# A change to a kernel

A Trainium2 kernel in Tile. Each change is traced through the code before it is run; then its result is given, and at the end why.

## The inputs

From the reference program:

~~~python
kernel_name = 'mk_gnn_ffn_d1_gnn_r16_0bcf02'
def setup_inputs(seed: int=0):
    np.random.seed(seed)
    _w = jnp.asarray
    def _rec_inputs():
        import jax
        import jax.numpy as jnp
        _gk = jax.random.key(seed)
        x = -0.0002117 + 1 * jax.random.normal(jax.random.fold_in(_gk, 1), (6250, 256), jnp.float32)
        _s = jax.random.randint(jax.random.fold_in(_gk, 2), (50000,), 0, 6250, jnp.int32)
        _d = jax.random.randint(jax.random.fold_in(_gk, 3), (50000,), 0, 6250, jnp.int32)
        _loop = jnp.arange(6250, dtype=jnp.int32)
        src = jnp.concatenate([_s, _d, _loop])
        dst = jnp.concatenate([_d, _s, _loop])
        _o = jnp.argsort(dst, stable=True)
        src = src[_o]
        dst = dst[_o]
        return (x, src, dst)
    x, src, dst = _rec_inputs()
    def _L0_gnn_setup():
        import jax, jax.numpy as jnp
        import numpy as np
        N_NODES = 6250
        N_EDGES = 100000
        IN_FEATS = 256
        OUT_FEATS = 256
        key = jax.random.key(seed)
        k1, k2, k3, k4, k5, k6 = jax.random.split(key, 6)
        h = jax.random.normal(k1, (N_NODES, IN_FEATS), dtype=jnp.float32)
        norm = jax.random.uniform(k2, (N_NODES, 1), dtype=jnp.float32)
        W = jax.random.normal(k3, (OUT_FEATS, IN_FEATS), dtype=jnp.float32) * (1.0 / np.sqrt(IN_FEATS))
        b = jax.random.normal(k4, (OUT_FEATS,), dtype=jnp.float32) * 0.01
        src = jax.random.randint(k5, (N_EDGES,), 0, N_NODES, dtype=jnp.int32)
        dst = jax.random.randint(k6, (N_EDGES,), 0, N_NODES, dtype=jnp.int32)
        return {'h': h, 'norm': norm, 'W': W, 'b': b, 'src': src, 'dst': dst}
    _L0_gnn_all = _L0_gnn_setup()
    _L0_gnn_in = {k: v for k, v in _L0_gnn_all.items() if k in ('W', 'b')}
    del _L0_gnn_all
    def _L0_ffn_setup():
        import jax, jax.numpy as jnp
        import numpy as np
        B, S, D, H, E, K = (8, 512, 256, 1024, 8, 2)
        key = jax.random.key(seed)
        ks = jax.random.split(key, 7)
        s_in = 1.0 / np.sqrt(D)
        s_hid = 1.0 / np.sqrt(H)
        return {'x': jax.random.normal(ks[0], (B, S, D), dtype=jnp.float32), 'Wg': jax.random.uniform(ks[1], (E, D), jnp.float32, -s_in, s_in), 'bg': jax.random.uniform(ks[2], (E,), jnp.float32, -s_in, s_in), 'W1': jax.random.uniform(ks[3], (E, H, D), jnp.float32, -s_in, s_in), 'b1': jax.random.uniform(ks[4], (E, H), jnp.float32, -s_in, s_in), 'W2': jax.random.uniform(ks[5], (E, D, H), jnp.float32, -s_hid, s_hid), 'b2': jax.random.uniform(ks[6], (E, D), jnp.float32, -s_hid, s_hid)}
    _L0_ffn_all = _L0_ffn_setup()
    _L0_ffn_in = {k: v for k, v in _L0_ffn_all.items() if k in ('Wg', 'bg', 'W1', 'b1', 'W2', 'b2')}
    del _L0_ffn_all
    return {'x': x, 'src': src, 'dst': dst, 'L0_gnn_W': _L0_gnn_in['W'], 'L0_gnn_b': _L0_gnn_in['b'], 'L0_ffn_Wg': _L0_ffn_in['Wg'], 'L0_ffn_bg': _L0_ffn_in['bg'], 'L0_ffn_W1': _L0_ffn_in['W1'], 'L0_ffn_b1': _L0_ffn_in['b1'], 'L0_ffn_W2': _L0_ffn_in['W2'], 'L0_ffn_b2': _L0_ffn_in['b2']}
~~~

## The kernel

This version passes the check below. Parts that the changes do not touch are left out, as marked.

~~~python
from contextlib import ExitStack
import concourse.bass as bass
import concourse.tile as tile
from concourse import mybir
from concourse._compat import with_exitstack
F32 = mybir.dt.float32
BF16 = mybir.dt.bfloat16
F16 = mybir.dt.float16
I32 = mybir.dt.int32
U32 = mybir.dt.uint32
SP = mybir.EngineType.SP
ACT = mybir.EngineType.Activation
AF = mybir.ActivationFunctionType
OP = mybir.AluOpType
PSUM = bass.MemoryType.PSUM
DRAM = bass.MemoryType.DRAM
P = 128
N = 6250
NT = 49
NP = NT * P
LAST = N - (NT - 1) * P
D = 256
E = 106250
NC = 831
PADS = NC * P - E
NE = 8
H = 1024
HB = H // P
EPS = 1e-5
FT = 256
CAP = 27 * FT
# ... lines 32 to 41 stand in the diff
SPREAD = 4.0
AHEAD = 6
UP = 2.0 ** 11
MASKS = 6
ROWS = 24
HC = 64
GROUP = 7
# ... lines 49 to 56 stand in the diff
ANY_HC = 16
ANY_LAG = 8
ANY_STEPS = (2 * N + NE * (FT - 1)) // FT
def ranges():
    found = []
    for c in range(NC):
        def off(n):
            q = n / N
            return SPREAD * (1.0 + (1e5 * q * (1.0 - q)) ** 0.5) if 0 < n < N else 0.0
        lo = next(n for n in range(N) if 17 * (n + 1) + off(n + 1) > c * P)
        hi = max(n for n in range(lo, min(N, lo + 400)) if 17 * n - off(n) <= c * P + P - 1)
        found.append((lo, hi))
    return found
def windows():
    found = []
    for c, (lo, hi) in enumerate(ranges()):
        if not found or hi >= found[-1][0] + P:
            found.append((min(lo // Q * Q, NP - P), []))
        assert found[-1][0] <= lo and hi < found[-1][0] + P
        found[-1][1].append(c)
    assert all(a[0] < b[0] for a, b in zip(found, found[1:])) and found[-1][0] % P == 0
    return found
WINDOWS = windows()
# ... lines 80 to 86 stand in the diff
        t, p = divmod(n0, P)
        n = min({0: 128, 64: 64}.get(p, 32), n1 - n0)
        parts.append((t, p, p + n))
        n0 += n
    return parts
class Shared:
    pass
def root(nc, pool, y, v, shape):
    r = pool.tile(shape, F32, name="rs")
    nc.scalar.activation(r, v, AF.Sqrt)
    nc.vector.reciprocal(y, r)
    s = pool.tile(shape, F32, name="rs2")
    nc.vector.tensor_mul(s, y, y)
    nc.vector.tensor_mul(s, s, v)
    nc.vector.tensor_scalar(s, s, -0.5, 1.5, op0=OP.mult, op1=OP.add)
    nc.vector.tensor_mul(y, y, s)
@with_exitstack
def in_order(ctx: ExitStack, tc: tile.TileContext, g: Shared):
    nc = tc.nc
    dram = ctx.enter_context(tc.tile_pool(name="fdram", bufs=1, space=DRAM))
    table = dram.tile([NP, 2 * D], F16, name="ftable")
    hq = dram.tile([NE * P, CAP, 2], F32, name="fhq")
    yq = dram.tile([P + USUAL * FT, D], F32, name="fyq")
    with (tc.manual_schedule(), tc.tile_pool(name="fdeg", bufs=2) as deg,
          tc.tile_pool(name="fdegp", bufs=1, space=PSUM) as degp):
        zero = deg.tile([P, FT * D // P], F32, name="zero", bufs=1)
        nc.gpsimd.memset(zero, 0.0)
        for e in range(NE):
            nc.gpsimd.dma_start(hq[e * P:(e + 1) * P, 0:FT, :].rearrange("p n k -> p (n k)"), zero)
        nc.gpsimd.dma_start(yq[0:P, :], zero[:, :D])
        rel = deg.tile([P, NC], I32, name="rel", bufs=1)
        nc.vector.tensor_copy(rel, g.rel)
        part2 = deg.tile([P, NC], I32, name="part2", bufs=1)
        nc.vector.tensor_scalar(part2, rel, 15, None, op0=OP.bitwise_and)
        lo = deg.tile([P, NC], BF16, name="lo", bufs=1)
        nc.vector.tensor_copy(lo, part2)
        part = deg.tile([P, NC], I32, name="part", bufs=1)
        nc.vector.tensor_scalar(part, rel, 4, None, op0=OP.arith_shift_right)
        hi = deg.tile([P, NC], BF16, name="hi", bufs=1)
        nc.vector.tensor_copy(hi, part)
        sixteen, blank, fold = g.sixteen, g.blank, g.fold
        st = deg.tile([P, NT, 6], F32, name="st", bufs=1)
        seen = 0
        counts = {}
        c16 = deg.tile([16, 2, NT, 8], F16, name="c16", bufs=1)
        cut = deg.tile([P, 2, NT], F32, name="cut", bufs=1)
        def look(n):
            nonlocal seen
            for t in range(seen, min(seen + n, NT)):
                nc.vector.bn_stats(st[:, t, :], g.xr[:, t, :])
            seen = min(seen + n, NT)
        def tally(c0, n):
            ol = deg.tile([P, 16, HC], BF16, name="ol")
            nc.vector.tensor_tensor(ol[:, :, :n], sixteen[:, :, :n],
                                    lo[:, None, c0:c0 + n].to_broadcast([P, 16, n]), op=OP.is_equal)
            oh = deg.tile([P, 8, HC], BF16, name="oh")
            nc.vector.tensor_tensor(oh[:, :, :n], sixteen[:, :8, :n],
                                    hi[:, None, c0:c0 + n].to_broadcast([P, 8, n]), op=OP.is_equal)
            for i in range(n):
                first = BASE[c0 + i] // 16
                u = first
                while u < first + 8:
                    k = u // (GROUP * 8)
                    v = min(first + 8, (k + 1) * GROUP * 8)
                    if k not in counts:
                        counts[k] = degp.tile([16, GROUP * 8], F32, name="count", bufs=2)
                        nc.tensor.matmul(counts[k], blank[:, 0:16], blank, start=True, stop=False)
                    nc.tensor.matmul(counts[k][:, u - k * GROUP * 8:v - k * GROUP * 8],
                                     ol[:, :, i], oh[:, u - first:v - first, i],
                                     start=False, stop=(c0 + i == FINAL[k * GROUP + GROUP - 1]))
                    u = v
        def counted(k):
            t0, t1 = k * GROUP, (k + 1) * GROUP
            count = counts.pop(k).rearrange("l (t h) -> l t h", h=8)
            nc.vector.tensor_copy(c16[:, 0, t0:t1, :], count)
            nc.vector.tensor_sub(c16[:, 1, t0:t1, :], count, c16[:, 0, t0:t1, :])
        pds, cols = {}, {}
        def degrees(k0, k1):
            t0, t1 = k0 * GROUP, k1 * GROUP
            pds[k0] = degp.tile([P, t1 - t0], F32, name="pd")
# ... lines 167 to 200 left out
        def scaled(k):
# ... lines 202 to 211 left out
            nc.scalar.activation(tab[k][:, :, 0:D], hf[k], AF.Copy)
# ... lines 213 to 219 left out
        sets = list(SETS)
        waiting = []
# ... lines 222 to 235 left out
        for c0 in range(0, NC, HC):
# ... lines 237 to 242 left out
            while FINAL[tallied * GROUP + GROUP - 1] < c0:
# ... lines 244 to 257 left out
    wts = ctx.enter_context(tc.tile_pool(name="fwts", bufs=3))
    keep = ctx.enter_context(tc.tile_pool(name="fkeep", bufs=1))
    work = ctx.enter_context(tc.tile_pool(name="fwork", bufs=2))
    psp = ctx.enter_context(tc.tile_pool(name="fpsp", bufs=2, space=PSUM))
# ... lines 262 to 269 left out
    below = keep.tile([P, P], BF16, name="below")
    nc.vector.tensor_scalar(below, g.jp, 0.0, None, op0=OP.is_gt)
    every = keep.tile([P, P], BF16, name="every")
    nc.vector.memset(every, 1.0)
# ... lines 274 to 277 left out
    at = keep.tile([P, NT, 2], F32, name="at")
# ... lines 279 to 281 left out
    for step, t1 in DONE:
        nc.vector.memset(bounds[:, t0:t1, :], float(P + (step + 1) * FT))
# ... lines 284 to 288 left out
    filled = keep.tile([P, NE], F32, name="filled")
    nc.vector.tensor_copy(filled, head)
# ... lines 291 to 298 left out
    most = keep.tile([P, NE], F32, name="most")
    nc.vector.memset(most, 0.0)
    zero = keep.tile([P, FT * D // P], F32, name="zero")
# ... lines 302 to 304 left out
    h2s, slots, columns_of = {}, {}, {}
# ... lines 306 to 309 left out
    def gather(c):
        rows[c] = rowpool.tile([P, 2 * D], F16, name="rows")
        nc.gpsimd.indirect_dma_start(
            out=rows[c], out_offset=None, in_=table[:, :],
            in_offset=bass.IndirectOffsetOnAxis(ap=g.src[:, c:c + 1], axis=0))
# ... lines 315 to 318 left out
    def add_up(c):
        w = WINDOW[c]
        chunks = WINDOWS[w][1]
        if c == chunks[0]:
            sums[w] = psp.tile([P, 2 * D], F32, name="ps")
        nc.tensor.matmul(sums[w], masks.pop(c), rows.pop(c), start=(c == chunks[0]), stop=(c == chunks[-1]))
    def centre():
        part = keep.tile([P, P], F32, name="part")
        nc.vector.memset(part, 1.0 / D)
        pm = psp.tile([P, D], F32, name="pt", bufs=1)
# ... lines 329 to 333 left out
        turned = psp.tile([P, 2, FT], F32, name="px", bufs=1)
# ... lines 335 to 337 left out
        gwT = work.tile([P, 2, FT], F32, name="turned", bufs=1)
        nc.scalar.activation(gwT, turned, AF.Copy)
        for k in range(2):
            pw = psp.tile([P, NE], F32, name="ph")
# ... lines 342 to 344 left out
        pw = psp.tile([P, NE], F32, name="ph")
# ... lines 346 to 348 left out
    def inputs_turned(t0, t1):
        turned = psp.tile([P, 2, FT], F32, name="px", bufs=1)
# ... lines 351 to 354 left out
        xT = work.tile([P, 2, FT], F32, name="turned", bufs=1)
        nc.scalar.activation(xT[:, :, :(t1 - t0) * P], turned[:, :, :(t1 - t0) * P], AF.Copy)
        turned_inputs[t0] = xT
    def inputs_scored(t0, t1):
        xT = turned_inputs.pop(t0)
        for t in range(t0, t1):
            px = psp.tile([P, NE], F32, name="ph")
            for k in range(2):
                nc.tensor.matmul(px, xT[:, k, (t - t0) * P:(t - t0 + 1) * P], wg[:, k, :],
                                 start=(k == 0), stop=(k == 1))
            nc.scalar.activation(xg[:, t, :], px, AF.Copy)
    def clear_results():
        for step in range(USUAL - SHORT, USUAL):
            r0 = P + step * FT + P
            nc.sync.dma_start(yq[r0:r0 + FT - P, :], zero[:, :D])
    kept = {w: (WINDOWS[w - 1][0] % P, WINDOWS[w][0] - WINDOWS[w - 1][0]) for w in range(1, len(WINDOWS))}
    keeps = {}
    for j, key in enumerate(sorted(set(kept.values()))):
        keeps[key] = keep.tile([P, 1], F32, name=f"keep{j}")
        nc.gpsimd.memset(keeps[key], 1.0)
        for t, p0, p1 in pieces(key[0], key[0] + key[1]):
            nc.gpsimd.memset(keeps[key][p0:p1, :], 0.0)
    whole, turned_sums, turned_inputs = {}, {}, {}
    rolled = None
    placed = known = sent = 0
    def join(w):
        nonlocal rolled
        n0 = WINDOWS[w][0]
        n1 = WINDOWS[w + 1][0] if w + 1 < len(WINDOWS) else NP
        ps = sums.pop(w)
        new = work.tile([P, D], F32, name="rolled", bufs=3)
        if w:
            nc.vector.scalar_tensor_tensor(new, rolled, keeps[kept[w]], ps[:, 0:D], op0=OP.mult, op1=OP.add)
        else:
            nc.vector.tensor_copy(new, ps[:, 0:D])
        nc.vector.tensor_add(new, ps[:, D:2 * D], new)
        rolled = new
        for t, p0, p1 in pieces(n0, n1):
            if p0 == 0:
                whole[t] = work.tile([P, D], F32, name="whole")
            nc.scalar.activation(whole[t][p0:p1, :], new[p0:p1, :], AF.Copy)
    def turn_sum(t):
        pt = psp.tile([P, 2, P], F32, name="pt", bufs=1)
        u = whole.pop(t)
        for k in range(2):
            nc.tensor.transpose(pt[:, k, :], u[:, k * P:(k + 1) * P], g.ident)
        uT = work.tile([P, 2, P], F32, name="uT")
        nc.scalar.activation(uT, pt, AF.Copy)
        turned_sums[t] = uT
    def linear(t):
        uT = turned_sums.pop(t)
        pl = psp.tile([P, D + NE], F32, name="pt", bufs=1)
        for k in range(2):
            nc.tensor.matmul(pl, uT[:, k, :], gw[:, k, :], start=(k == 0), stop=(k == 1))
        turned_sums[t] = pl
    def route(t):
        nonlocal placed, known, sent
        xt = g.xr[:, t, :]
        pl = turned_sums.pop(t)
        nc.vector.scalar_tensor_tensor(xt, pl[:, :D], g.norm[:, t:t + 1], xt, op0=OP.mult, op1=OP.add)
        score = work.tile([P, NE], F32, name="score")
        nc.vector.scalar_tensor_tensor(score, pl[:, D:], g.norm[:, t:t + 1], xg[:, t, :], op0=OP.mult, op1=OP.add)
        yield
        st = work.tile([P, 6], F32, name="st")
        nc.vector.bn_stats(st, xt)
        mv = work.tile([P, 2], F32, name="mv")
        nc.vector.bn_aggr(mv, st)
        v = work.tile([P, 1], F32, name="v")
        nc.vector.tensor_scalar(v, mv[:, 1:2], EPS, None, op0=OP.add)
        yield
        half = work.tile([P, 1], I32, name="rh")
        nc.vector.tensor_scalar(half, v.bitcast(I32), 1, None, op0=OP.arith_shift_right)
        guess = work.tile([P, 1], I32, name="ry")
        nc.vector.tensor_scalar(guess, half, -1.0, float(0x5f3759df), op0=OP.mult, op1=OP.add)
        rstd = guess.bitcast(F32)
        vh = work.tile([P, 1], F32, name="rv")
        nc.vector.tensor_scalar(vh, v, -0.5, None, op0=OP.mult)
        r = work.tile([P, 1], F32, name="rs")
        for i in range(3):
            if i == 1:
                yield
            nc.vector.tensor_scalar(r, rstd, rstd, vh, op0=OP.mult, op1=OP.mult)
            nc.vector.tensor_scalar(rstd, r, 1.5, rstd, op0=OP.add, op1=OP.mult)
        yield
        nc.vector.scalar_tensor_tensor(score, minus, mv[:, 0:1], score, op0=OP.mult, op1=OP.add)
        sc = work.tile([P, NE], F32, name="sc")
        nc.vector.scalar_tensor_tensor(sc, score, rstd, bgs, op0=OP.mult, op1=OP.add)
        mx = work.tile([P, NE], F32, name="mx")
        nc.vector.max(mx, sc)
        ix = work.tile([P, NE], U32, name="ix")
        nc.vector.max_index(ix, mx, sc)
        ixf = work.tile([P, 2], F32, name="ixf")
        nc.vector.tensor_copy(ixf, ix[:, 0:2])
        yield
        sel = work.tile([P, 2, NE], F32, name="sel")
        for j in range(2):
# ... lines 451 to 459 stand in the diff
            nc.vector.tensor_scalar(front, front, valid, None, op0=OP.mult)
        ex = work.tile([P, 1], F32, name="ex")
        nc.vector.tensor_sub(ex, mx[:, 1:2], mx[:, 0:1])
        nc.scalar.activation(ex, ex, AF.Exp)
        yield
        for _ in range(LATE[t]):
# ... lines 466 to 477 stand in the diff
        nc.vector.reciprocal(pr[:, 0:1], pr[:, 1:2])
        nc.vector.tensor_mul(pr[:, 1:2], ex, pr[:, 0:1])
        col = work.tile([1, 2, NE], I32, name="col")
        nc.vector.tensor_sub(col[:, 0], filled[0:1, :], head[0:1, :])
        columns_of[t] = col
# ... lines 483 to 497 stand in the diff
        slots[t] = work.tile([P, 2 * P], F32, name="slots", bufs=1)
        nc.vector.tensor_scalar(slots[t], g.places, slotf[:, 0:1], None, op0=OP.is_equal)
        nc.vector.scalar_tensor_tensor(slots[t], g.places, slotf[:, 1:2], slots[t], op0=OP.is_equal, op1=OP.add)
        yield
        sort(t)
        yield
        posf = pos[:, t, :]
        for j in range(2):
            nc.vector.scalar_tensor_tensor(scr, sel[:, j], 1.0, place, op0=OP.mult, op1=OP.mult,
                                           accum_out=posf[:, j:j + 1])
        if t == NT - 1:
            nc.vector.tensor_scalar(posf, posf, dump, None, op0=OP.add)
        nc.vector.tensor_scalar(at[:, t, :], posf, float(LATER), None, op0=OP.add)
        if t == NT - 1:
            nc.vector.tensor_scalar(at[:, t, :], at[:, t, :], valid, None, op0=OP.mult)
        known += 1
        send(t)
        sent += 1
    def sort(t):
        px = psp.tile([P, 2, 2 * P], F32, name="px", bufs=1)
        for k in range(2):
            nc.tensor.matmul(px[:, k, :], h2s[t][:, k * P:(k + 1) * P], slots[t], start=True, stop=True)
        nc.scalar.activation(ordered[:, 0:2 * P, :].rearrange("p n k -> p k n"), px, AF.Copy)
    def send(t):
        col = columns_of.pop(t)
        why = "a queue never holds more than all nodes, nor a tile more than two rows for each"
        to = nc.values_load_multi_w_load_instructions(
            col[:, 0], engines=(SP,), min_val=0, max_val=CAP - SLOTS, skip_runtime_bounds_check_because=why)[1]
        of = nc.values_load_multi_w_load_instructions(
            col[:, 1], engines=(SP,), min_val=0, max_val=2 * P, skip_runtime_bounds_check_because=why)[1]
        for e in range(NE):
            nc.sync.dma_start(hq[e * P:(e + 1) * P, bass.ds(to[e], SLOTS), :], ordered[:, bass.ds(of[e], SLOTS), :])
    steps = {}
    def rows_of(step):
        return P if USUAL - SHORT <= step < USUAL else FT
    def choose(step):
        n = rows_of(step)
        seen = placed
        left = work.tile([P, NE], F32, name="left")
        nc.vector.tensor_sub(left, filled, taken)
        lm = work.tile([P, NE], F32, name="lm")
        nc.vector.max(lm, left)
        li = work.tile([P, NE], U32, name="li")
        nc.vector.max_index(li, lm, left)
        lf = work.tile([P, 1], F32, name="lf")
        nc.vector.tensor_copy(lf, li[:, 0:1])
        yield
        which = work.tile([P, NE], F32, name="which")
        nc.vector.tensor_scalar(which, g.col_f[:, :NE], lf, None, op0=OP.is_equal)
        upto = work.tile([P, NE], F32, name="upto")
        nc.vector.scalar_tensor_tensor(upto, taken, float(n), filled, op0=OP.add, op1=OP.min)
        assert seen == placed
        first = work.tile([P, NE], F32, name="first")
        nc.vector.scalar_tensor_tensor(first, upto, -float(n), head, op0=OP.add, op1=OP.max)
        yield
        of = work.tile([P, 3], F32, name="of")
        scr = work.tile([P, NE], F32, name="scr")
        for i, v in enumerate((first, taken, upto)):
            nc.vector.scalar_tensor_tensor(scr, which, 1.0, v, op0=OP.mult, op1=OP.mult, accum_out=of[:, i:i + 1])
        go = work.tile([P, 2], I32, name="go", bufs=5)
        nc.vector.tensor_scalar(go[:, 0:1], lf, float(P), None, op0=OP.mult)
        nc.vector.scalar_tensor_tensor(go[:, 1:2], lf, -float(CAP), of[:, 0:1], op0=OP.mult, op1=OP.add)
        steps[step] = dict(go=go, known=seen)
        yield
        more = work.tile([P, NE], F32, name="more")
        nc.vector.tensor_sub(more, upto, taken)
        nc.vector.tensor_mul(more, more, which)
        nc.vector.tensor_add(taken, taken, more)
        assert known >= seen
        to = work.tile([P, 1], F32, name="to")
        nc.vector.tensor_scalar(to, of[:, 0:1], -1.0, float(P + step * FT - LATER), op0=OP.mult, op1=OP.add)
        mine = work.tile([P, NT, 2], F32, name="mine")
        nc.vector.tensor_scalar(mine, pos, of[:, 1:2], None, op0=OP.is_ge)
        nc.vector.scalar_tensor_tensor(mine, pos, of[:, 2:3], mine, op0=OP.is_lt, op1=OP.mult)
        nc.vector.scalar_tensor_tensor(at, mine, to, at, op0=OP.mult, op1=OP.add)
    def load_first(step):
        f = steps[step]
        f["we"] = nc.values_load(f["go"][0:1, 0:1], engines=(SP,), min_val=0, max_val=(NE - 1) * P)
        f["w1"] = wts.tile([P, W1C], F32, name="w1")
        nc.sync.dma_start(f["w1"], g.W1[bass.ds(f["we"], P), :])
    def load_rows(step):
# ... lines 579 to 587 stand in the diff
        nc.sync.dma_start(f["w2"], g.W2[bass.ds(f["we"], P), :])
    def fetch(step):
        for _ in choose(step):
            yield
            if step in steps and "w1" not in steps[step]:
                load_first(step)
        while sent < steps[step]["known"]:
# ... lines 595 to 600 stand in the diff
        n = rows_of(step)
        if b == 0:
            f["hid"] = work.tile([P, HB, FT], F32, name="hid")
        if b % 2 == 0:
# ... lines 605 to 611 stand in the diff
                nc.scalar.activation(f["hid"][:, b - 1 + i, :n], ph[:, i, :n], AF.Relu,
                                     bias=w1[:, 2 * H + b - 1 + i:2 * H + b + i])
    def down(step, i):
        f = steps[step]
        a = i // 4
        if i % 4 == 0:
            f["py"] = psp.tile([P, D], F32, name="py")
        for b in (2 * (i % 4), 2 * (i % 4) + 1):
            nc.tensor.matmul(f["py"], f["hid"][:, b, a * P:(a + 1) * P], f["w2"][:, b * D:(b + 1) * D],
                             start=(b == 0), stop=(b == HB - 1))
        if i % 4 == 3:
            y = work.tile([P, D], F32, name="y", bufs=4)
            nc.vector.tensor_add(y, f["py"], f["w2"][:, HB * D:])
            r0 = P + step * FT + a * P
            w = nc.sync.dma_start(yq[r0:r0 + P, :], y)
            free_order(w, reads, "results are written once, and read once written")
            writes.append((step, w))
        if i == 4 * rows_of(step) // P - 1:
            del steps[step]
    tasks = {}
    def plan_at(s, fn, *args):
        tasks.setdefault(s, []).append((fn, args))
    def run(parts):
        for _ in parts:
            pass
    def in_parts(s, fn, *args):
        def part(s):
            if next(parts, True) is None:
                tasks.setdefault(s + 1, []).insert(0, (part, (s + 1,)))
        parts = fn(*args)
        plan_at(s, part, s)
    earliest = {}
    for t in range(NT):
        s = FINAL[t] + 1
        plan_at(s + 4, turn_sum, t)
        plan_at(s + 7, linear, t)
        in_parts(s + 8, route, t)
# ... lines 649 to 655 stand in the diff
    for t in range(0, NT, 2):
        plan_at(4 + t // 2 * 3, inputs_turned, t, min(t + 2, NT))
        plan_at(6 + t // 2 * 3, inputs_scored, t, min(t + 2, NT))
    plan_at(30, clear_results)
# ... lines 660 to 666 stand in the diff
    def read_back(pool, where, t, j, upto=USUAL - 1):
        yb = pool.tile([P, D], F32, name="yb", bufs=12)
        r = nc.gpsimd.indirect_dma_start(
            out=yb, out_offset=None, in_=yq[0:P + (upto + 1) * FT, :],
            in_offset=bass.IndirectOffsetOnAxis(ap=where[:, t, j:j + 1], axis=0))
        free_order(r, [w for step, w in writes if step > upto], "rows of later steps aren't read")
        reads.append(r)
        return t, j, yb
    def add_in(t, j, yb):
        nc.vector.scalar_tensor_tensor(g.xr[:, t, :], yb, prob[:, t, j:j + 1], g.xr[:, t, :],
                                       op0=OP.mult, op1=OP.add)
    def store(t0, t1, engine=None):
        engine = engine or nc.scalar
        full = min(t1, NT - 1)
        if full > t0:
            engine.dma_start(g.out[t0 * P:full * P, :].rearrange("(t p) d -> p t d", p=P), g.xr[:, t0:full, :])
# ... lines 683 to 690 stand in the diff
            up(step, cur)
        else:
            down(step, cur - HB)
        cur += 1
        if cur == HB + 4 * rows_of(step) // P:
            done += 1
            cur = 0
    with tc.manual_schedule():
        with rowp as rowpool:
            for c in range(AHEAD):
                gather(c)
            for c in range(MASKS):
                mask(c)
            for s in range(NC):
                if s + AHEAD < NC:
                    gather(s + AHEAD)
                if s + MASKS < NC:
                    mask(s + MASKS)
                add_up(s)
                for fn, args in tasks.pop(s, []):
                    fn(*args)
                next_piece(s)
                if s % 4 == 0 and earliest.get(done + 1, NC) <= s:
                    next_piece(s)
        with tc.tile_pool(name="ftail", bufs=2) as pool:
            s = NC
            pend = []
            plan = list(DONE)
            got = asked = allowed = stored = 0
            latest = 0
            since = {}
            def take():
                nonlocal got, stored
                t, j, yb = pend.pop(0)[1]
                add_in(t, j, yb)
                got += 1
                if got == 2 * stored + 11:
                    store(stored, stored + 4, nc.gpsimd)
                    stored += 4
            while done < USUAL or tasks or len(plan) > 1 or asked < 2 * allowed or pend:
                for fn, args in tasks.pop(s, []):
                    fn(*args)
                if s > all_sent:
                    if chosen < min(USUAL, done + 4):
                        run(choose(chosen))
                        chosen += 1
                    if loaded2 < min(loaded1, done + 3):
                        load_second(loaded2)
                        loaded2 += 1
                    if loaded1 < min(chosen, done + (cur >= HB) + 3):
                        load_first(loaded1)
                        load_rows(loaded1)
                        loaded1 += 1
                was = done
                next_piece(s)
                if done > was:
                    since[was] = s
                if len(plan) > 1 and done > plan[0][0] and s >= since.get(plan[0][0], 0) + 6 \
                        and asked == 2 * allowed:
                    step, t1 = plan.pop(0)
                    results(allowed, t1, float(P + (step + 1) * FT))
                    allowed = t1
                    latest = step
                if asked < 2 * allowed and s % (4 if s > all_sent else 2):
                    pend.append((s, read_back(pool, rowat, asked // 2, asked % 2, latest)))
                    asked += 1
                if pend and (done == USUAL or len(pend) > 10 or s >= pend[0][0] + 8):
                    take()
                s += 1
            results(allowed, NT, float(P + USUAL * FT))
            late = work.tile([P, NT, 2], F32, name="late", bufs=1)
            missed = work.tile([P, 2], F32, name="missed")
            nc.vector.tensor_tensor(late, at, bounds, op=OP.is_ge)
            nc.vector.tensor_reduce(missed[:, 0:1], late, op=OP.add, axis=mybir.AxisListType.XY)
            nc.vector.tensor_reduce(missed[:, 1:2], most, op=OP.max, axis=mybir.AxisListType.X)
            nc.vector.tensor_scalar(missed[:, 1:2], missed[:, 1:2], float(SLOTS), None, op0=OP.is_gt)
            nc.vector.tensor_add(missed[:, 0:1], missed[:, 0:1], missed[:, 1:2])
            nc.vector.tensor_add(missed[:, 0:1], missed[:, 0:1], g.outside)
            ones = work.tile([P, 1], F32, name="ones")
            nc.vector.memset(ones, 1.0)
            pm = psp.tile([1, 1], F32, name="pt", bufs=1)
# ... lines 772 to 781 left out
def any_order(ctx: ExitStack, tc: tile.TileContext, g: Shared, dstT):
    nc = tc.nc
    consts = ctx.enter_context(tc.tile_pool(name="aconsts", bufs=1))
    src, xr, norm = g.src, g.xr, g.norm
    gW, gb, Wg, bg, W1, W2, out = g.gW, g.gb, g.Wg, g.bg, g.W1, g.W2, g.out
    dram = ctx.enter_context(tc.tile_pool(name="adram", bufs=1, space=DRAM))
    table = dram.tile([NP, D], F32, name="table")
    hq = dram.tile([QR + P, D], F32, name="hq")
    yq = dram.tile([ANY_STEPS * FT, D], F32, name="yq")
# ... lines 791 to 806 left out
    before = consts.tile([P, P], F32, name="before")
    nc.vector.tensor_scalar(before, jp, 0.0, None, op0=OP.is_lt)
# ... lines 809 to 814 left out
    below = consts.tile([P, P], BF16, name="below")
    nc.vector.tensor_scalar(below, jp, 0.0, None, op0=OP.is_gt)
    every = consts.tile([P, P], BF16, name="every")
    nc.vector.memset(every, 1.0)
# ... lines 819 to 846 left out
    with (tc.tile_pool(name="adeg", bufs=2) as deg, tc.tile_pool(name="alin", bufs=2) as lin,
          tc.tile_pool(name="adegp", bufs=1, space=PSUM) as degp,
          tc.tile_pool(name="alinp", bufs=2, space=PSUM) as linp):
# ... lines 850 to 876 left out
        for t0 in range(0, NT, 7):
            mv, rstd = layernorm_stats(lin, range(t0, t0 + 7), 7)
            y = lin.tile([P, 7, D], F32, name="y")
            for i in range(7):
                h = normalise(lin, t0 + i, i, mv, rstd)
                pt = linp.tile([P, 2, P], F32, name="pt")
                for k in range(2):
                    nc.tensor.transpose(pt[:, k, :], h[:, k * P:(k + 1) * P], ident)
                hT = lin.tile([P, 2, P], F32, name="hT")
                nc.scalar.activation(hT, pt, AF.Copy)
                py = linp.tile([P, D], F32, name="py")
# ... lines 888 to 890 left out
                nc.scalar.activation(y[:, i, :], py, AF.Copy, scale=norm[:, t0 + i:t0 + i + 1])
            nc.sync.dma_start(table[t0 * P:(t0 + 7) * P, :].rearrange("(t p) d -> p t d", p=P), y)
    with (tc.tile_pool(name="aedge", bufs=4) as edge,
          tc.tile_pool(name="aedgep", bufs=3, space=PSUM) as edgep):
        dstf = edge.tile([P, NC], F32, name="dstf", bufs=1)
        nc.vector.tensor_copy(dstf, dst)
        rows, same, index = {}, {}, {}
        def gather(c):
            rows[c] = edge.tile([P, D], F32, name="rows", bufs=ANY_AHEAD + 4)
            nc.gpsimd.indirect_dma_start(
                out=rows[c], out_offset=None, in_=table[:, :],
                in_offset=bass.IndirectOffsetOnAxis(ap=src[:, c:c + 1], axis=0))
        def compare(c0, n):
# ... lines 904 to 908 left out
            scr = edge.tile([P, P], F32, name="scr")
            for i in range(n):
                nc.vector.tensor_scalar(sm[:, i, :], pd[:, i, :], dstf[:, c0 + i:c0 + i + 1], None,
                                        op0=OP.is_equal)
                nc.vector.scalar_tensor_tensor(scr, sm[:, i, :], 1.0, before, op0=OP.mult, op1=OP.mult,
# ... lines 914 to 924 left out
        def scatter(c):
# ... lines 926 to 928 left out
            nc.scalar.activation(o, ps, AF.Copy)
            nc.gpsimd.indirect_dma_start(
                out=sums[c % COPIES][:, :],
                out_offset=bass.IndirectOffsetOnAxis(ap=index.pop(c), axis=0),
# ... lines 933 to 942 left out
    wts = ctx.enter_context(tc.tile_pool(name="awts", bufs=2))
    keep = ctx.enter_context(tc.tile_pool(name="akeep", bufs=1))
    work = ctx.enter_context(tc.tile_pool(name="awork", bufs=2))
    ffnp = ctx.enter_context(tc.tile_pool(name="affnp", bufs=2, space=PSUM))
# ... lines 947 to 954 left out
    filled = keep.tile([P, NE], F32, name="filled")
    nc.vector.tensor_copy(filled, first_row)
# ... lines 957 to 965 left out
    blank = keep.tile([P, 2 * FT // P, D], F32, name="blank")
    nc.gpsimd.memset(blank, 0.0)
    def blank_ends():
        ends = work.tile([1, NE], I32, name="ends", bufs=1)
        nc.vector.tensor_copy(ends, filled[0:1, :])
        for e in range(NE):
            end = nc.values_load(ends[0:1, e:e + 1], engines=(ACT,), min_val=0, max_val=QR - 2 * FT)
            nc.scalar.dma_start(hq[bass.ds(end, 2 * FT), :].rearrange("(a p) d -> p a d", p=P), blank)
    def mix(tiles):
# ... lines 975 to 990 left out
        for i, t in enumerate(tiles):
            nc.vector.tensor_scalar(h2[:, i, :], xr[:, t, :], mv[:, i, 0:1], rstd[:, i:i + 1],
                                    op0=OP.subtract, op1=OP.mult)
            pt = ffnp.tile([P, 2, P], F32, name="pt")
            for k in range(2):
                nc.tensor.transpose(pt[:, k, :], h2[:, i, k * P:(k + 1) * P], ident)
            hT = work.tile([P, 2, P], F32, name="hT")
            nc.vector.tensor_copy(hT, pt)
            pg = ffnp.tile([P, NE], F32, name="pt")
# ... lines 1000 to 1016 left out
        sel = work.tile([P, 2, n, NE], F32, name="sel")
        for j in range(2):
            nc.vector.tensor_tensor(sel[:, j], col_f[:, None, :NE].to_broadcast([P, n, NE]),
                                    ixf[:, :, j:j + 1].to_broadcast([P, n, NE]), op=OP.is_equal)
        if tiles[-1] == NT - 1:
            nc.vector.tensor_scalar(sel[:, :, n - 1, :], sel[:, :, n - 1, :], valid, None, op0=OP.mult)
        both = work.tile([P, n, NE], BF16, name="both")
        nc.vector.tensor_add(both, sel[:, 0], sel[:, 1])
        pp = ffnp.tile([P, 2, n, NE], F32, name="pt")
        nc.tensor.matmul(pp[:, 0], below, both, start=True, stop=True)
        nc.tensor.matmul(pp[:, 1], every, both, start=True, stop=True)
        place = work.tile([P, n, NE], F32, name="place")
        for i in range(n):
            nc.vector.tensor_add(place[:, i, :], pp[:, 0, i, :], filled)
            nc.vector.tensor_add(filled, pp[:, 1, i, :], filled)
        posf = work.tile([P, n, 2], F32, name="posf")
        scr = work.tile([P, NE], F32, name="scr")
        for i in range(n):
            for j in range(2):
                nc.vector.scalar_tensor_tensor(scr, sel[:, j, i, :], 1.0, place[:, i, :], op0=OP.mult, op1=OP.mult,
# ... lines 1037 to 1042 left out
        nc.vector.tensor_scalar(part, posi, FT.bit_length() - 1, None, op0=OP.arith_shift_right)
        nc.vector.tensor_copy(block[:, t0:t0 + n, :], part)
        part2 = work.tile([P, n, 2], I32, name="part2")
        nc.vector.tensor_scalar(part2, posi, FT - 1, None, op0=OP.bitwise_and)
        nc.vector.tensor_copy(within[:, t0:t0 + n, :], part2)
        for i, t in enumerate(tiles):
            for j in range(2):
                ixs = work.tile([P, 1], I32, name="ixs", bufs=4)
                nc.vector.tensor_copy(ixs, posf[:, i, j:j + 1])
                nc.gpsimd.indirect_dma_start(
                    out=hq[:, :], out_offset=bass.IndirectOffsetOnAxis(ap=ixs, axis=0),
                    in_=h2[:, i, :], in_offset=None)
    def choose(step):
        left = work.tile([P, NE], F32, name="left")
        nc.vector.tensor_sub(left, filled, taken)
# ... lines 1058 to 1066 left out
        scr = work.tile([P, NE], F32, name="scr")
        nc.vector.scalar_tensor_tensor(scr, which, 1.0, taken, op0=OP.mult, op1=OP.mult, accum_out=rowf)
        nc.vector.scalar_tensor_tensor(taken, which, float(FT), taken, op0=OP.mult, op1=OP.add)
# ... lines 1070 to 1072 left out
        if step:
            bk = work.tile([P, 1], F32, name="bk")
            nc.vector.tensor_scalar(bk, rowf, 1.0 / FT, None, op0=OP.mult)
            mine = work.tile([P, NT, 2], F32, name="mine")
            nc.vector.tensor_scalar(mine, block, bk, float(step * FT), op0=OP.is_equal, op1=OP.mult)
            nc.vector.tensor_add(start, start, mine)
        return go
    def fetch(step):
        go = choose(step)
        we = nc.values_load(go[0:1, 0:1], engines=(SP,), min_val=0, max_val=(NE - 1) * P)
        row = nc.values_load(go[0:1, 1:2], engines=(SP,), min_val=0, max_val=QR - FT)
        xs = work.tile([P, 2, D], F32, name="xs")
        nc.sync.dma_start(xs, hq[bass.ds(row, FT), :].rearrange("(a p) d -> p a d", p=P))
        w1 = wts.tile([P, W1C], F32, name="w1")
        nc.sync.dma_start(w1, W1[bass.ds(we, P), :])
        w2 = wts.tile([P, W2C], F32, name="w2")
        nc.sync.dma_start(w2, W2[bass.ds(we, P), :])
        return step, xs, w1, w2
    def up(step, xs, w1, w2):
        px = ffnp.tile([P, 2, FT], F32, name="px", bufs=1)
        for a in range(2):
            for k in range(2):
                nc.tensor.transpose(px[:, k, a * P:(a + 1) * P], xs[:, a, k * P:(k + 1) * P], ident)
        xT = work.tile([P, 2, FT], F32, name="xT")
        nc.vector.tensor_copy(xT, px)
        hid = work.tile([P, HB, FT], F32, name="hid")
        for b in range(HB):
            ph = ffnp.tile([P, FT], F32, name="ph", bufs=3)
            for k in range(2):
                nc.tensor.matmul(ph, w1[:, k * H + b * P:k * H + (b + 1) * P], xT[:, k, :],
                                 start=(k == 0), stop=(k == 1))
            nc.scalar.activation(hid[:, b, :], ph, AF.Relu, bias=w1[:, 2 * H + b:2 * H + b + 1])
        return hid
    def down(step, xs, w1, w2, hid):
        ys = work.tile([P, 2, D], F32, name="ys")
        for a in range(2):
            py = ffnp.tile([P, D], F32, name="py")
            for b in range(HB):
                nc.tensor.matmul(py, hid[:, b, a * P:(a + 1) * P], w2[:, b * D:(b + 1) * D],
                                 start=(b == 0), stop=(b == HB - 1))
            nc.vector.tensor_add(ys[:, a, :], py, w2[:, HB * D:])
        nc.sync.dma_start(yq[step * FT:(step + 1) * FT, :].rearrange("(a p) d -> p a d", p=P), ys)
# ... lines 1115 to 1117 left out
    done = started = 0
    def advance(upto):
        nonlocal pending, done, started
        while done < upto:
            while started < min(upto, done + 2):
# ... lines 1123 to 1129 left out
            done += 1
    for k, tiles in enumerate(groups):
# ... lines 1132 to 1137 left out
    for k, tiles in enumerate(groups):
        for t in tiles:
            for j in range(2):
# ... lines 1141 to 1143 left out
                nc.gpsimd.indirect_dma_start(
                    out=yb, out_offset=None, in_=yq[:, :],
                    in_offset=bass.IndirectOffsetOnAxis(ap=ixs, axis=0))
# ... lines 1147 to 1155 left out
def gnn_ffn(ctx: ExitStack, tc: tile.TileContext, x, srcT, dstT, low, gW, gb, Wg, bg, W1, W2, out):
# ... lines 1157 to 1159 left out
    consts = ctx.enter_context(tc.tile_pool(name="consts", bufs=1))
# ... lines 1161 to 1213 left out
def kernel(x, src, dst, L0_gnn_W, L0_gnn_b, L0_ffn_Wg, L0_ffn_bg, L0_ffn_W1, L0_ffn_b1, L0_ffn_W2, L0_ffn_b2):
# ... lines 1215 to 1223 left out
    arrays = {
# ... lines 1225 to 1232 left out
        "W1": np.ascontiguousarray(np.concatenate([
            np.asarray(L0_ffn_W1).transpose(0, 2, 1).reshape(NE, 2, P, H).transpose(0, 2, 1, 3).reshape(NE * P, 2 * H),
            np.asarray(L0_ffn_b1).reshape(NE, HB, P).transpose(0, 2, 1).reshape(NE * P, HB)], axis=1)),
        "W2": np.ascontiguousarray(np.concatenate([
            np.asarray(L0_ffn_W2).transpose(0, 2, 1).reshape(NE, HB, P, D).transpose(0, 2, 1, 3).reshape(NE * P, HB * D),
# ... lines 1238 to 1247 left out
~~~

## The check

Each version is built for the chip and then run in the instruction-level simulator with its race detector on. The run must end, and the outputs must be finite and agree with the reference within bounds. A version can fail by a data race, a semaphore race, a deadlock, NaN or inf, wrong values, a read of memory that it has not written, or a refusal by the build. The simulator fills memory that was never written with NaN and refuses most reads of bytes that still belong to an earlier tile. Tile gives a tile its slot at its first write; tiles of one tag take their slots in the order in which the code first writes them, while other ready work may be reordered; a deadlock over slots is found when the kernel is built. The race detector takes semaphore waits and drains, with what follows from them, as order. Queue order serves between TensorE's matmuls and transposes, except in the row-tile case below; on another engine it does not order a compute instruction's write after an earlier compute instruction's read, whatever the distance. It also counts as data races, when nothing orders them, two engines on one PSUM bank and 32-partition quadrant, reads included; two matmuls from different row tiles of one tiling mode into one bank and quadrant; and two Pool instructions in which different Q7 cores both read or both write the same 16 partitions, the cores being counted from each operand's start partition. A wait on an engine's compute instruction covers its earlier compute instructions. Most reads of SBUF or PSUM bytes last written under another tensor's name are refused, padding included.

## Change 1, to the kernel above

~~~diff
--- before.py
+++ after.py
@@ -32,10 +32,9 @@
 QR = NE * CAP
 SLOTS = 64
 FIRST_STEP = 3
-EXTRA = (42, 44, 46)
-FOLLOWS = [t for t in range(FIRST_STEP, NT) for _ in range(1 + (t in EXTRA))]
-USUAL = len(FOLLOWS) + 7
-SHORT = 4
+FOLLOWS = list(range(FIRST_STEP, NT))
+USUAL = len(FOLLOWS) + 10
+SHORT = 6
 W1C = 2 * H + HB
 W2C = HB * D + D
 Q = 32
@@ -49,8 +48,8 @@
 SETS = ((0, 1), (1, 3), (3, 5), (5, 7))
 SHARED = 4
 SHIFT = 1.0 / 16
-DONE = ((40, 29), (42, 33), (43, 34), (44, 35), (45, 36), (46, 38), (47, 39), (48, 40), (49, 41), (50, 42),
-        (51, 44), (52, 45), (53, 46), (54, 47), (USUAL - 1, NT))
+DONE = ((40, 32), (42, 34), (44, 36), (46, 38), (47, 40), (48, 41), (49, 42), (50, 43), (51, 44), (52, 45),
+        (53, 46), (54, 47), (USUAL - 1, NT))
 LATER = 1 << 17
 COPIES = 3
 ANY_AHEAD = 12
@@ -80,7 +79,8 @@
 WINDOW = [w for w, (n0, chunks) in enumerate(WINDOWS) for c in chunks]
 BASE = [WINDOWS[w][0] for w in WINDOW]
 FINAL = [max(chunks[-1] for n0, chunks in WINDOWS if n0 < (t + 1) * P) for t in range(NT)]
-LATE = [(3 if FINAL[t + 1] - FINAL[t] == 9 else 2) if t < NT - 2 else 0 for t in range(NT)]
+LATE = [next(n for n in (2, 0, 1, 3) if not 7 + n <= FINAL[t + 1] - FINAL[t] <= 12 + n) if t < NT - 1 else 0
+        for t in range(NT)]
 def pieces(n0, n1):
     parts = []
     while n0 < n1:
@@ -451,9 +451,9 @@
             nc.vector.tensor_scalar(sel[:, j], g.col_f[:, :NE], ixf[:, j:j + 1], None, op0=OP.is_equal)
         if t == NT - 1:
             nc.vector.tensor_scalar(sel, sel, valid, None, op0=OP.mult)
-        both = work.tile([P, NE], BF16, name="both")
-        nc.vector.tensor_add(both, sel[:, 0], sel[:, 1])
-        front = work.tile([P, NE], BF16, name="front")
+        both = work.tile([P, 2, NE], BF16, name="both")
+        nc.vector.tensor_add(both[:, 0], sel[:, 0], sel[:, 1])
+        front = both[:, 1]
         nc.vector.tensor_scalar(front, g.col_f[:, :NE], ixf[:, 0:1], None, op0=OP.is_gt)
         nc.vector.scalar_tensor_tensor(front, g.col_f[:, :NE], ixf[:, 1:2], front, op0=OP.is_gt, op1=OP.add)
         if t == NT - 1:
@@ -466,12 +466,9 @@
             yield
         h2s[t] = work.tile([P, D], F32, name="h2", bufs=3)
         nc.vector.tensor_scalar(h2s[t], xt, mv[:, 0:1], rstd, op0=OP.subtract, op1=OP.mult)
-        pp = psp.tile([P, 4, NE], F32, name="pt", bufs=1)
-        nc.tensor.matmul(pp[:, 0], below, both, start=True, stop=True)
-        nc.tensor.matmul(pp[:, 1], below, both, start=True, stop=False)
-        nc.tensor.matmul(pp[:, 1], every, front, start=False, stop=True)
-        nc.tensor.matmul(pp[:, 2], every, both, start=True, stop=True)
-        nc.tensor.matmul(pp[:, 3], every, front, start=True, stop=True)
+        pp = psp.tile([P, 3, NE], F32, name="pt", bufs=1)
+        nc.tensor.matmul(pp[:, 0], below, both[:, 0], start=True, stop=True)
+        nc.tensor.matmul(pp[:, 1:3], every, both, start=True, stop=True)
         yield
         pr = prob[:, t, :]
         nc.vector.tensor_scalar(pr[:, 1:2], ex, 1.0, None, op0=OP.add)
@@ -483,15 +480,18 @@
         yield
         place = work.tile([P, NE], F32, name="place")
         nc.vector.tensor_add(place, pp[:, 0], filled)
-        nc.vector.tensor_add(filled, pp[:, 2], filled)
-        nc.vector.tensor_max(most, pp[:, 2], most)
+        local = work.tile([P, NE], F32, name="local")
+        nc.vector.tensor_sub(local, pp[:, 2], filled)
+        nc.vector.tensor_add(local, local, place)
+        nc.vector.tensor_add(filled, pp[:, 1], filled)
+        nc.vector.tensor_max(most, pp[:, 1], most)
         placed += 1
         scr = work.tile([P, NE], F32, name="scr")
         slotf = work.tile([P, 2], F32, name="slotf")
         for j in range(2):
-            nc.vector.scalar_tensor_tensor(scr, sel[:, j], 1.0, pp[:, 1], op0=OP.mult, op1=OP.mult,
+            nc.vector.scalar_tensor_tensor(scr, sel[:, j], 1.0, local, op0=OP.mult, op1=OP.mult,
                                            accum_out=slotf[:, j:j + 1])
-        nc.vector.tensor_copy(col[:, 1], pp[0:1, 3])
+        nc.vector.tensor_copy(col[:, 1], pp[0:1, 2])
         if t == NT - 1:
             nc.vector.tensor_scalar(slotf, slotf, dump, None, op0=OP.add)
         yield
@@ -579,9 +579,9 @@
         f = steps[step]
         assert sent >= f["known"]
         col = nc.values_load(f["go"][0:1, 1:2], engines=(SP,), min_val=0, max_val=CAP - FT)
-        f["xT"] = work.tile([P, FT, 2], F32, name="xT", bufs=4)
+        f["xs"] = work.tile([P, FT, 2], F32, name="xs", bufs=3)
         n = rows_of(step)
-        nc.sync.dma_start(f["xT"][:, :n, :], hq[bass.ds(f["we"], P), bass.ds(col, n), :])
+        nc.sync.dma_start(f["xs"][:, :n, :], hq[bass.ds(f["we"], P), bass.ds(col, n), :])
     def load_second(step):
         f = steps[step]
         f["w2"] = wts.tile([P, W2C], F32, name="w2")
@@ -595,6 +595,11 @@
             yield
         load_rows(step)
         load_second(step)
+    def part_halves(step):
+        f = steps[step]
+        n = rows_of(step)
+        f["xT"] = work.tile([P, 2, FT], F32, name="xT")
+        nc.scalar.activation(f["xT"][:, :, :n], f["xs"][:, :n, :].rearrange("p n k -> p k n"), AF.Copy)
     def up(step, b):
         f = steps[step]
         w1 = f["w1"]
@@ -605,7 +610,7 @@
             f["ph"] = psp.tile([P, 2, FT], F32, name="ph")
         ph = f["ph"]
         for k in range(2):
-            nc.tensor.matmul(ph[:, b % 2, :n], w1[:, k * H + b * P:k * H + (b + 1) * P], f["xT"][:, :n, k],
+            nc.tensor.matmul(ph[:, b % 2, :n], w1[:, k * H + b * P:k * H + (b + 1) * P], f["xT"][:, k, :n],
                              start=(k == 0), stop=(k == 1))
         if b % 2:
             for i in range(2):
@@ -649,7 +654,7 @@
         s += LATE[t]
         for i, step in enumerate(k for k, tile in enumerate(FOLLOWS) if tile == t):
             in_parts(s + 17 + 4 * i, fetch, step)
-            earliest[step] = s + 31 + 4 * i
+            earliest[step] = s + 33 + 4 * i
     for w, (n0, chunks) in enumerate(WINDOWS):
         tasks.setdefault(chunks[-1] + 1, []).insert(0, (join, (w,)))
     plan_at(3, centre)
@@ -660,7 +665,7 @@
     chosen = loaded1 = loaded2 = len(FOLLOWS)
     all_sent = FINAL[NT - 1] + 1 + 22
     cur = 0
-    done = 0
+    done = parted = 0
     def results(t0, t1, bound):
         nc.vector.scalar_tensor_tensor(rowat[:, t0:t1, :], at[:, t0:t1, :], bound, at[:, t0:t1, :],
                                        op0=OP.is_lt, op1=OP.mult)
@@ -683,8 +688,11 @@
         if t1 == NT:
             engine.dma_start(g.out[(NT - 1) * P:N, :], g.xr[:LAST, NT - 1, :])
     def next_piece(s):
-        nonlocal cur, done
+        nonlocal cur, done, parted
         step = done
+        if "xs" in steps.get(parted, {}) and s >= earliest.get(parted, 0) - 2 and (parted == step or cur >= 13):
+            part_halves(parted)
+            parted += 1
         if step >= USUAL or "xT" not in steps.get(step, {}) or s < earliest.get(step, 0):
             return
         if cur < HB:
~~~

### Trace

1. Hunks in order.
 - Constants: `FOLLOWS` has one step per tile, 3..48, so 46; `USUAL` = 56 as before (49 + 7); `SHORT` 4 → 6.
 - `DONE`: new pairs of step and tile limit.
 - `LATE`: a `next(...)` over n in (2, 0, 1, 3), without default.
 - `both` becomes [P, 2, NE] BF16, and `front` is its second half.
 - `pp`: 3 slices under tag `pt`, two matmuls instead of five.
 - `local` is a new work tile that replaces the old `pp[:, 1]`.
 - `load_rows` writes `xs` (bufs=3).
 - `part_halves` is new: ScalarE writes `xT` (work, default bufs=2).
 - `up` reads `xT[:, k, :n]`.
 - `earliest` +33.
 - `next_piece` gains `parted`.

2. Does `LATE` find an n for every tile? A gap of 10, 11 or 12 satisfies none and would raise, so gaps matter. A window starts at the first c whose hi reaches the old base + 128. By hand, the early bases are 0, 96, 160, 256, 320, and the window starts after bases 96, 160 and 320 are chunks 27, 36 and 56. So FINAL[0..2] = 26, 35, 55, with gaps 9 and 20. Around 1088..1376 the starts 157, 178 and 195 give 21 and 17. After 4768 the bases are 4832, 4864, 4928, then steps of 64 up to 5888, then 5984, 6080, 6144. The starts after 4832 and 4928 are 654 and 667, a gap of 13. At the end, the starts after 5824, 5984 and 6080 are 788, 810 and 823, so FINAL[45..48] = 787, 809, 822, 830, with gaps 22, 13, 8. Regular tiles have about 17. No 10..12 appears: gap 9 takes n=3, 13 takes n=0, 8 takes n=2. The generator ends, with LATE[46]=0, LATE[47]=2, LATE[48]=0.

3. Do the merged matmuls compute the same numbers? `nc.tensor.matmul(pp[:, 1:3], every, both, ...)` gives the column sums of both halves, 16 columns in one bank. The old `pp[:, 1]` was below·both + every·front. Now `local` = `pp[:, 2]` − filled + `place`, with `place` = `pp[:, 0]` + filled, taken before `filled` is updated. These are small integers, exact in fp32. Each VectorE instruction has one PSUM input. The bf16 values 0, 1, 2 are exact, and both halves are written before the matmuls. It closes.

4. `xs` layout: hq rows land as [P, n, 2], and `f["xs"][:, :n, :].rearrange("p n k -> p k n")` reads only the n loaded columns. `up` reads `xT[:, k, :n]`. Short steps use n=128 on both sides. Every byte read was written, and ScalarE may read and write SBUF.

5. `DONE` and `SHORT`: `clear_results` zeroes the second halves of steps 50..55, and `down` writes only the first halves there. Placements beyond a bound are counted in `late`. What follows from `missed` is in lines left out.

6. How many `xT` tiles can be open? There are two slots. The guard is `(parted == step or cur >= 13)`. For a full step `cur` takes 13, 14 and 15, so three calls pass the second alternative, and each may raise `parted` by one. Nothing bounds `parted` by step + 1. Can `parted` be step + 3 within a step whose `up` calls are done? The slots would be: step's own (all readers already issued), step + 1, step + 2 in step's old slot, and step + 3 wanting step + 1's slot before `up(step + 1)` has been issued.

7. In the main loop `s >= earliest.get(parted, 0) - 2` spaces the parts, since the earliest values lie about 17 apart. Steps 46 and up have no entry, so the default 0 lets them through. The tail needs counting.
 - Step 43 (t=46): s = 810 + 0, earliest 843.
 - Step 44 (t=47): 823 + 2 + 33 = 858.
 - Step 45 (t=48): 831 + 33 = 864.
 - `all_sent` = 853.
 Step 42 (earliest 788 + 2 + 33 = 823) is over by 843 if the schedule is not far behind; its spacing of 20 leaves room for 16 pieces. Step 43 runs at s = 843..858. At 856 `cur` is 13 and 856 ≥ 856, so 44 is parted. At 857 and 858, 45 needs s ≥ 862 and stays.

8. Loads. At s=854 `chosen` goes to 47 (limit done + 4 = 47), and with `cur` = 11 the limit `done + (cur >= HB) + 3` is 47, so step 46 is loaded. At 859 done is 44, so `chosen` becomes 48. At 867 `cur` is 8, the limit is 48, and step 47 is loaded: `f["xs"]` exists. Its slot, that of `xs` 44, was freed by the part at 856.

9. Step 44 runs at 859..874. Before `cur` = 13, `parted` = 45 differs from step 44 and nothing is parted. At 872 (`cur` 13) 45 is parted. At 873 (`cur` 14) 46 is parted, into the slot of 44, whose `up` matmuls were issued long before. At 874 (`cur` 15) 47 has `xs`, the default earliest is 0, and `cur >= 13` holds, so `part_halves(47)` is issued. Its `xT` needs the slot of `xT` 45. The readers of `xT` 45 are the matmuls of `up(45, 0..7)`, which begin at 875.

10. Does this only stall, or close a cycle? The copy into `xT` 47 is a ScalarE instruction inside `tc.manual_schedule()`. `up(45)` fills `ph`, tag bufs=2, one tile per two b. The releases of `ph` are `nc.scalar.activation(f["hid"]..., AF.Relu...)`, also ScalarE and issued after the copy. The Trainium skill's VectorE/ScalarE queue statement (PSUM page) is that ScalarE is strict FIFO. So b = 0..3 may fill both `ph` slots, b = 4 waits for a Relu, the Relu waits behind the copy, and the copy waits for b = 7. The cycle is closed.

11. Could a small lag remove it? A lag of a few pieces moves 859 by a few, while steps 46 and 47 are still loaded by `cur` = 8, seven pieces before the third part at `cur` 15. The later full steps 45..49 offer the same three calls. Reordering the Relus ahead would avoid the cycle, but `manual_schedule` keeps the written order on an engine, judged by its name; its body is not printed.

12. Does overlap under one tag always kill? The `pt` overlap of the earlier version (t=47, n=0, gap 8: `pp` written at s+14, next `pl` at s+15, `pp` read at s+16) has its waiting write on TensorE and its releasing reads on VectorE, which do not depend on that write. That is a stall. Here the releasing chain passes through the blocked engine itself, which is different.

13. Weighing: the arithmetic, shapes and gaps close. The open fault is the third `part_halves` in one step, at `cur` 15 of step 44, which asks for a slot whose readers depend on ScalarE work queued behind it. It does not depend on timing, since the loop counters are Python values. The expected outcome is a deadlock over the `xT` slots, found when the kernel is built. The remaining doubt is the exact pace of the tail and the freedom of the scheduler.

Verdict before the run: it deadlocks (chance of passing: 17 in 100).

### Result

The version deadlocked.

~~~text
DeadlockException: Deadlock detected!
Tile ph_20056 (needed by I-20057, InstMatmult from kernel.py::613) is waiting for a slot of tag 'ph' (without tag= or offset=, a tile's tag is its name) of pool 'fpsp' (bufs=2); all of that tag's slots are held by ph_20027, ph_20039.
Tile xT_19980 (needed by I-19981, InstActivation from kernel.py::602) is waiting for a slot of tag 'xT' (without tag= or offset=, a tile's tag is its name) of pool 'fwork' (bufs=2); all of that tag's slots are held by xT_19967, xT_19971.
Tile w1_20096 (needed by I-20097, InstDMACopy from kernel.py::577) is waiting for a slot of tag 'w1' (without tag= or offset=, a tile's tag is its name) of pool 'fwts' (bufs=3); all of that tag's slots are held by w1_19677, w1_19762, w1_19917.
If the tiles on a line above must be live at the same time, raise bufs= for their tag or give some of them another tag.
  line 1252, in kernel: with tile.TileContext(nc) as tc:
~~~

## Trying a fix

Steps 9 and 10 hold: `xT_19980`, from the copy at line 602, is the third part asked for during step 44; `xT_19967` and `xT_19971` hold both slots, and `ph_20056` waits behind it. The part-ahead must stop at `step + 1`.

~~~diff
--- before.py
+++ after.py
@@ -691,5 +691,6 @@
         nonlocal cur, done, parted
         step = done
-        if "xs" in steps.get(parted, {}) and s >= earliest.get(parted, 0) - 2 and (parted == step or cur >= 13):
+        if "xs" in steps.get(parted, {}) and s >= earliest.get(parted, 0) - 2 \
+                and (parted == step or (parted == step + 1 and cur >= 13)):
             part_halves(parted)
             parted += 1
~~~

At `cur` 13 or later every `up` call of the current step is issued, so parting only the next step reuses a slot whose readers precede it. Short steps end at `cur` 11, so the step after a short one parts at its own start. The `xs` loads reach at most `done + 3`, which three slots carry once the current step is parted. The `w1` wait should dissolve too. Remaining risks are a hidden fault in the tail and the new `DONE` and `SHORT` bounds, which weigh less. Chance of passing: 83 in 100.

The patched version passed the check.

The run confirms that with parting stopped at `step + 1` the build ends and the outputs agree; the patched version was not run on a chip. The patch cures the fault for the check. It gives up only the copies two and three steps ahead and keeps the one-step overlap. More `xT` slots would be another place to mend, at the price of SBUF; no run tested that.

## Why change 1 failed

The rule comes from the code and the check: a tag of two slots can take a third tile only after the readers of one of the two tiles that hold them, and inside `tc.manual_schedule()` those readers must not depend on work written behind the waiting write on its own engine. The Trainium skill's PSUM page calls ScalarE strict FIFO. Before the change `load_rows` wrote `xT` by DMA, with `bufs=4`, and the load limits kept it to `done + 3`; no ScalarE instruction waited for an `xT` slot.

On a chip. The build stops while the instructions are being ordered, so no program exists and nothing reaches a chip.

The trace in hindsight. The verdict before the run was right, and by the real cause. Steps 6, 9 and 10 decided it, and they hold. The patched version changes only the guard and passes, which bears this out.

Step 11 rested on the name of `manual_schedule`; the result shows a build in which the Relus did not get past the copy. The pace of the tail is settled as far as too many parts were issued; the message does not name the step numbers, so 45, 46 and 47 remain a recount. The window bases in step 2 were not fully printed, yet the build got past `LATE`, so no gap lacked a choice. Step 5 left `missed` open. The patched version's outputs agree with the reference, but the lines that act on `missed` are left out, so this does not show that no placement passed a bound.

To carry over. When a change adds a prefetch into a tag, whatever its number of slots, count how many tiles its guard may open before the readers of the oldest are issued, and check whether the engine that blocks on the slot also issues the work those readers need.
